# A change to a kernel

A Trainium2 kernel in raw Bass. Each change is traced through the code before it is run; then its result is given, and at the end why.

## The inputs

From the reference program:

~~~python
kernel_name = 'mk_recurrent_d2_jaxref_r8_d0f701'
~~~

The reference program's inputs, by name, type and shape:

~~~text
L0_attn_q: float32 [2, 1024, 256]
L0_attn_Wq: float32 [256, 2048]
L0_attn_bq: float32 [2048]
L0_attn_Wk: float32 [256, 128]
L0_attn_bk: float32 [128]
L0_attn_Wv: float32 [256, 128]
L0_attn_bv: float32 [128]
L0_attn_Wo: float32 [2048, 256]
L0_attn_bo: float32 [256]
L0_ffn_router_weight: float32 [64, 256]
L0_ffn_e_bias: float32 [64]
L0_ffn_w_gate: float32 [64, 256, 88]
L0_ffn_w_up: float32 [64, 256, 88]
L0_ffn_w_down: float32 [64, 88, 256]
L0_ffn_sh_gate: float32 [256, 88]
L0_ffn_sh_up: float32 [256, 88]
L0_ffn_sh_down: float32 [88, 256]
L1_attn_weight_qkv: float32 [384, 256]
L1_attn_weight_proj: float32 [256, 256]
L1_ffn_w_fc: float32 [1024, 256]
L1_ffn_w_proj: float32 [256, 1024]
~~~

## The kernel

This version passes the check below. Parts that the changes do not touch are left out, as marked.

~~~python
from contextlib import ExitStack
import concourse.bass as bass
from concourse import mybir
F32 = mybir.dt.float32
F16 = mybir.dt.float16
I32 = mybir.dt.int32
I16 = mybir.dt.int16
ACT = mybir.ActivationFunctionType
ALU = mybir.AluOpType
AX = mybir.AxisListType
P = 128
BATCH, SEQ, D = 2, 1024, 256
NTOK = BATCH * SEQ
NT = NTOK // P
KH = D // P
HQ, DH = 16, 128
NE, FF, TOPK, GROUPS, TOPG = 64, 88, 8, 8, 4
# ... lines 18 to 28 left out
GE = 16
NG = NE // GE
HT = NT // 2
BIG, SENTINEL = 3.0e38, -3.0e38
UNSEL = 256.0
A_BITS, A_BASE = 0x0FF0, 0x0F00
XR = 8
WG = 2
# ... lines 37 to 61 stand in the diff
FC = 4
PW = GT * P
ZW = D + 8
KV1 = NKV1 * HD1
LAST = NP - 1
AHEAD = 3
WSCALE = 256.0
QKV_PARTS = ((slice(0, REP1 * HD1), WSCALE * 0.5 / HD1 ** 0.5), (slice(REP1 * HD1, GS1), WSCALE))
def build(nc, q, router, Wkv, Wo, shared, sd, wgu_d, wdn_d, wqkv, wpo, wpo4, wfc, wpj, out):
# ... lines 71 to 76 left out
    with ExitStack() as ctx:
        def sb(name, shape, dt=F32):
            return ctx.enter_context(nc.sbuf_tensor(name, shape, dt))
        def sem(name):
            return ctx.enter_context(nc.semaphore(name))
        two = [ctx.enter_context(nc.psum_tensor(f"two{i}", [P, 1024], F32)) for i in range(4)]
        def bk_(i):
            return two[i // 2][:, (i % 2) * 512:(i % 2) * 512 + 512]
        x = sb("x", [P, NT, D])
        xr = sb("xr", [P, NT, D + NE])
# ... lines 87 to 93 stand in the diff
        wqT_lo = sb("wqT_lo", [P, KH, QKV1], F16)
        wpoT = sb("wpoT", [P, KH, D])
        wpoS = [sb(f"wpoS{i}", [P, D]) for i in range(2)]
        WoS = sb("WoS", [P, D])
        router_s = sb("router_s", [P, KH * NE + NE])
        rwT = router_s[:, 0:KH * NE].rearrange("p (k e) -> p k e", k=KH)
        eb_b = router_s[:, KH * NE:KH * NE + NE]
        shared_s = sb("shared_s", [P, 2 * KH * FF + D])
        sgu = shared_s[:, 0:2 * KH * FF].rearrange("p (m k f) -> p m k f", m=2, k=KH)
        bo_b = shared_s[:, 2 * KH * FF:2 * KH * FF + D]
        bks = sb("bks", [P, 1])
        ident = sb("ident", [P, P])
        ident16 = sb("ident16", [P, P], F16)
        ones = sb("ones", [P, P])
        ones16 = sb("ones16", [P, P], F16)
# ... lines 109 to 125 left out
        idxE = sb("idxE", [P, NE], I32)
        nmax = sb("nmax", [P, NT])
        rsum = sb("rsum", [P, NT])
        rinv = sb("rinv", [P, NT])
        A = sb("A", [P, 8192])
        xT = A[:, 0:4096].rearrange("p (t k n) -> p t k n", t=NT, k=KH)
        Wo_s = A[:, 4096:8192].rearrange("p (h n) -> p h n", h=HQ)
        sh_t = [A[0:FF, 5632 + 512 * i:6144 + 512 * i] for i in range(2)]
# ... lines 134 to 140 stand in the diff
        def f_te(at):
            return F[:, at:at + 1024].rearrange("p (t e) -> p t e", t=NT)
        s_sc, s_masked, s_rep = f_te(1024), f_te(3328), f_te(4352)
        s_w = s_sc
        t_hi1 = F[:, 2048:2304].rearrange("p (g j) -> p g j", j=4)
        t_lo1 = F[:, 2304:2560].rearrange("p (g j) -> p g j", j=4)
        t_hi2, t_m2, t_l2, t_lo2 = [F[:, 2560 + 128 * i:2688 + 128 * i].rearrange("p (g j) -> p g j", j=2)
                                    for i in range(4)]
        t_hi3, t_m3, t_l3, t_lo3 = [F[:, 3072 + 64 * i:3136 + 64 * i].rearrange("p (g j) -> p g j", j=1)
                                    for i in range(4)]
        H = F[:, 8128:9664].bitcast(F16)
# ... lines 152 to 154 left out
        hot_a = F[:, 9728:10752].bitcast(F16).rearrange("p (t a e) -> p t a e", a=SA, t=NT)
        hot_b = F[:, 10752:12800].bitcast(F16).rearrange("p (b t e) -> p b t e", b=SB, t=NT)
        Wkv_s = F[:, 12800:13314]
        bkc, bvc = Wkv_s[:, 512:513], Wkv_s[:, 513:514]
        Wk_s, Wv_s = [Wkv_s[:, 256 * i:256 * i + 256].rearrange("p (k n) -> p k n", k=KH) for i in range(2)]
        v_i = F[:, 13314:13826].bitcast(I16).rearrange("p (g t e) -> p g t e", g=NG, t=NT)
        a_i, b_i = [F[:, 13826 + 128 * i:13954 + 128 * i].bitcast(I16).rearrange("p (t e) -> p t e", t=NT) for i in range(2)]
        slot_m = F[:, 14082:14338].rearrange("p (b e) -> p b e", e=GE)
        slot_l = F[:, 14338:14402].bitcast(F16).rearrange("p (a b) -> p a b", a=SA)
        sdn = F[0:FF, 14402:14658]
        before16 = F[:, 14658:14722].bitcast(F16)
        tid, diag, empty = [F[:, 14722 + 16 * i:14738 + 16 * i] for i in range(3)]
        tid_i = F[:, 14770:14786].bitcast(I32)
        diag16 = F[:, 14786:14794].bitcast(F16)
        maskA, slotR, lnv = F[:, 14794:14802], F[:, 14802:14818], F[:, 14818:14834]
        wfc_s, wpj_s = F[:, 0:2048], F[:, 2048:4096]
        wqkv_s = F[:, 4096:4864].rearrange("p (k n) -> p k n", k=KH)
# ... lines 172 to 178 stand in the diff
            assert at[0] <= 10752, at
            return F[:, at[0] - n:at[0]]
        xh = [l1(GT * D).rearrange("p (q d) -> p q d", q=GT) for _ in range(2)]
        xT_hi, xT_lo = [l1(GT * D // 2).bitcast(F16).rearrange("p (k n) -> p k n", k=KH) for _ in range(2)]
        kv0 = [l1(2 * KV1).rearrange("p (g c) -> p g c", c=2 * HD1) for _ in range(2)]
        own = [l1(2 * KV1).rearrange("p (s g d) -> p s g d", s=2, d=HD1) for _ in range(2)]
        dkv = l1(2 * KV1).rearrange("p (g c) -> p g c", c=2 * HD1)
# ... lines 186 to 193 left out
        ring = [W[:, 1216 * r:1216 * r + 1216] for r in range(3)] + [F[:, 5376 + 1216 * r:6592 + 1216 * r] for r in range(2)]
        wgu = [w[:, 0:704].rearrange("p (e k n) -> p e k n", e=WG, k=KH) for w in ring]
        wdn = [w[0:FF, 704:1216].rearrange("p (e n) -> p e n", e=WG) for w in ring]
        xg = [W[:, 3648 + 320 * r:3968 + 320 * r] for r in range(7)] + [F[:, 7808:8128]]
# ... lines 198 to 205 left out
        wpj2 = W[:, 4096:4096 + FF1 // P * ZW // 2].bitcast(F16).rearrange("p (c n) -> p c n", n=ZW)
        sq = W[:, 5152:7200]
        hiT = [A[:, 1024 * i:1024 * i + 1024].bitcast(F16) for i in range(2)]
        loT = [A[:, 2048 + 1024 * i:3072 + 1024 * i].bitcast(F16) for i in range(2)]
# ... lines 210 to 219 left out
        ld_x = [sem(f"ld_x{c}") for c in range(4)]
        ld_w0 = sem("ld_w0")
        ld_kv = sem("ld_kv")
        ld_w1 = sem("ld_w1")
        ld_wo = sem("ld_wo")
        ld_w2 = sem("ld_w2")
        ld_sh = sem("ld_sh")
        ld_e = [sem(f"ld_e{r}") for r in range(WR)]
        consts, ident_ready, zero_ready = sem("consts"), sem("ident_ready"), sem("zero_ready")
        pool_seq = sem("pool_seq")
        wos_done = sem("wos_done")
        dve = sem("dve_seq")
        act = sem("act_seq")
        ln1_var, ln1_std, ln1_pow, rstd_ready, xn_ready, xn_stored, den_ready = [sem(n) for n in (
            "ln1_var", "ln1_std", "ln1_pow", "rstd_ready", "xn_ready", "xn_stored", "den_ready")]
        sc_ready, sig_ready = sem("sc_ready"), sem("sig_ready")
# ... lines 236 to 243 stand in the diff
        sgu_ps, stanh_ready, shT_ready, sdn_ps, sy_ready, acc_init = [sem(n) for n in (
            "sgu_ps", "stanh_ready", "shT_ready", "sdn_ps", "sy_ready", "acc_init")]
        xg_ld = [sem(f"xg_ld{r}") for r in range(XR)]
        xgT_ps, xgT_ready, gu_ps, gtanh_ready, h_ready, hT_ps, hT_ready, y_ps, y_ready = [sem(n) for n in (
# ... lines 248 to 255 stand in the diff
        scale_ready, qkv_ps, kv_ready1, own_ready, prod_ready, dif_ready, td_ready, tdv_ready, attT_ps, attT_ready, s1_ps, s1_used = [
            sem(n) for n in ("scale_ready", "qkv_ps", "kv_ready1", "own_ready", "prod_ready", "dif_ready", "td_ready",
                             "tdv_ready", "attT_ps", "attT_ready", "s1_ps", "s1_used")]
        cs_ps, wpj2_ready, wpo_ready, fc_ps, gelu_ready, sq_ready, sqsum_ready, zhalf_ready, hi_ready, lo_ready = [
            sem(n) for n in ("cs_ps", "wpj2_ready", "wpo_ready", "fc_ps", "gelu_ready", "sq_ready", "sqsum_ready",
                             "zhalf_ready", "hi_ready", "lo_ready")]
        v_in, root_ready = sem("v_in"), sem("root_ready")
        z_ps, ztanh_ready, zu_ready, out_ready, out_last, out_stored = [sem(n) for n in (
# ... lines 264 to 276 left out
        def q_cols(w, cols):
            return w[:, :, :].rearrange("p k (g c) -> p (k g) c", c=GS1)[:, :, cols]
        def root_cols(p):
            return slice(0 if p + 2 < NP else 2 * GT, 3 * GT if p >= 0 else 2 * GT)
        block = ctx.enter_context(nc.Block())
        @block.sync
        def _(sp):
# ... lines 284 to 288 left out
            sp.dma_start(A[:, 4096:8192], Wo).then_inc(ld_wo, 16)
# ... lines 290 to 311 left out
            for g in range(WR, NE // WG):
# ... lines 313 to 320 left out
                if g - WR == 13:
                    sp.wait_ge(slot_ps, NG)
# ... lines 323 to 335 left out
            for p in range(2, NP):
                load_acc(0, p)
                load_acc(1, p)
            for p in range(NP):
                if p < LAST:
                    sp.wait_ge(out_ready, p + 1)
                for q_ in range(GT):
                    t = p + NP * q_
# ... lines 344 to 348 left out
        def _(pool):
            step = [0]
            def then(ins):
                step[0] += 1
                ins.then_inc(pool_seq, 1)
                pool.wait_ge(pool_seq, step[0])
# ... lines 355 to 372 left out
            def root(c):
                cols = slice(4 * c, 4 * c + 4)
                pool.wait_ge(ln1_var, c + 1)
                pool.tensor_tensor(rstd[:, cols], lnv[:, cols], expo[:, 0:4], ALU.pow).then_inc(ln1_pow, 1)
# ... lines 377 to 402 left out
            pool.wait_ge(idxE_ready, 1)
# ... lines 404 to 407 left out
            for n in range(NE):
                if n + XR - 1 < NE:
                    if (n + XR - 1) % GE == 0:
                        pool.wait_ge(idxE_ready, (n + XR - 1) // GE + 1)
# ... lines 412 to 414 left out
                    pool.wait_ge(y_added[n % 2], 16 * (n // 2))
                pool.indirect_dma_start(out=acc_d[n % 2][:, :],
                                        out_offset=bass.IndirectOffsetOnAxis(ap=idxE[:, n:n + 1], axis=0),
                                        in_=ysb[n % YS], in_offset=None, compute_op=ALU.add)\
                    .then_inc(y_added[n % 2], 16)
            def total(p):
                pool.wait_ge(acc_ld[p], 32)
# ... lines 422 to 428 stand in the diff
                if p == 1:
                    pool.wait_ge(silu_first, 2)
                else:
                    pool.wait_ge(silu_ready, p - 1)
                pool.tensor_tensor(pair(x, p), pair(x, p), tg[p % 2], ALU.add).then_inc(x1_ready, 1)
            def weigh(p):
                pool.wait_ge(td_ready, p + 1)
# ... lines 436 to 447 left out
            for p in range(-AHEAD, NP):
                if p >= 0:
                    weigh(p)
                if 1 < p + AHEAD < NP:
# ... lines 452 to 455 left out
                if 0 < p + AHEAD < NP:
# ... lines 457 to 460 left out
        def _(sc):
            step = [0]
            def then(ins):
                step[0] += 1
                ins.then_inc(act, 1)
                sc.wait_ge(act, step[0])
# ... lines 467 to 474 left out
            def take_xT(t):
                sc.wait_ge(xT_ps, t + 1)
                sc.activation(xT[:, t, :, :], bk_(t % 2)[:, 0:D].rearrange("p (k n) -> p k n", k=KH), ACT.Copy)\
# ... lines 478 to 482 left out
            def sigmoid(h):
                sc.wait_ge(sc_ready, h + 1)
                sc.activation(s_sig[:, HT * h:HT * h + HT, :], s_sig[:, HT * h:HT * h + HT, :], ACT.Copy, bias=0.5, scale=0.5)\
# ... lines 486 to 497 left out
            def take_k(c):
                sc.wait_ge(kv_ps, 2 * c + 1)
                sc.activation(kT[:, 512 * c:512 * c + 512], bk_(4 + 2 * (c % 2)), ACT.Identity, bias=bks[:, 0:1],
                              scale=1.0 / DH).then_inc(kv_ready, 1)
            def take_vT(c):
                sc.wait_ge(kv_ps, 2 * c + 2)
                sc.activation(vT[:, 512 * c:512 * c + 512], bk_(5 + 2 * (c % 2)), ACT.Identity, bias=bvc, scale=1.0)\
# ... lines 505 to 512 stand in the diff
                    sc.activation(hot_a[:, t], hot_a[:, t], ACT.Copy, scale=tid[:, t:t + 1]).then_inc(tid_ready, 1)
            sc.wait_ge(bks_ready, 1)
            take_k(0)
            sigmoid(1)
            take_vT(0)
            take_k(1)
            take_vT(1)
# ... lines 520 to 524 left out
            number(0, 0, ACT_T // 2)
            take_vT(3)
            number(0, ACT_T // 2, ACT_T)
# ... lines 528 to 534 left out
            def shared_out(c, j):
                sc.wait_ge(sdn_ps, 2 * c + j + 1)
                t = SC * c + 2 * j
                sc.activation(xn[:, t:t + 2, :], bk_(0).rearrange("p (t d) -> p t d", t=2), ACT.Copy, scale=0.5)\
                    .then_inc(sy_ready, 1)
# ... lines 540 to 542 left out
            def take_positions():
                sc.wait_ge(pos_ps, 2)
                sc.activation(v_i[:, 1], pos(1).rearrange("p (e t) -> p t e", t=NT), ACT.Copy).then_inc(pos_act, 1)
                sc.activation(v_i[:, 2:4], bk_(0).rearrange("p (g e t) -> p g t e", g=2, t=NT), ACT.Copy).then_inc(pos_act, 1)
            def exps(t):
                sc.wait_ge(nmax_ready, t + 1)
                if t >= 2:
# ... lines 550 to 569 stand in the diff
                    sc.wait_ge(gu_ps, n - 1)
                sc.activation(xgT[n % 2], bk_(2)[:, 0:D].rearrange("p (k n) -> p k n", k=KH), ACT.Copy)\
                    .then_inc(xgT_ready, 1)
            def take_h(n):
                sc.wait_ge(hT_ps, n + 1)
                if n >= 2:
                    sc.wait_ge(y_ps, n - 1)
                sc.activation(hT[n % 2], hT_bank[n % 2], ACT.Copy).then_inc(hT_ready, 1)
            turn(0)
            for n in range(NE):
# ... lines 580 to 589 left out
                if n in DOWN_AT:
                    shared_out(*DOWN_AT[n])
                if n in UP_AT:
                    shared_gate(UP_AT[n])
                if n == START - 1:
                    exps(0)
                for step_ in beside(n):
                    attention_step(*step_)
                if n in NUMBER_AT:
                    g, half = NUMBER_AT[n]
                    number(g, ACT_T // 2 * half, ACT_T // 2 * (half + 1))
                if n == SUM_AT - 2:
                    sc.wait_ge(ld_w1, 32)
                    sc.wait_ge(slot_ps, NG)
                    for m, w in enumerate((wfc_s, wpj_s)):
                        sc.activation(tern_tmp, w, ACT.Abs,
                                      accum_out=gsum[:, m:m + 1]).then_inc(gsum_ready, 1)
                        sc.wait_ge(gsum_ready, m + 1)
                if n == SUM_AT:
                    sc.wait_ge(gw_ps, 1)
                    sc.activation(gwv[:, :], bk_(3)[:, 0:2], ACT.Copy, scale=1.0 / (FF1 * D)).then_inc(gw_ready, 1)
                if n == WAT:
                    sc.wait_ge(ld_w2, 48)
                    for cols, scale in QKV_PARTS:
# ... lines 614 to 622 stand in the diff
                    sc.wait_ge(acc_ready, p - 1)
                else:
                    sc.wait_ge(tot_first, p + 1)
                if p == 2:
                    sc.wait_ge(x1_first, 1)
                elif p > 2:
                    sc.wait_ge(x1_ready, p - 2)
                for q_ in range(GT):
                    t = p + NP * q_
                    sc.activation(tg[p % 2][:, q_, :], tot[:, t, :], ACT.Tanh, scale=half_rden[:, t:t + 1]).then_inc(gate_ready, 1)
            def high_x(p):
# ... lines 634 to 637 left out
                sc.activation(xT_hi, bk_(0).rearrange("p (k n) -> p k n", k=KH), ACT.Copy).then_inc(xT_hi_ready, 1)
            def take_kv(p):
# ... lines 640 to 644 left out
                sc.activation(kv0[p % 2], old, ACT.Copy, scale=kvscale[p % 2][:, 0:1])
                sc.activation(own[p % 2][:, 0], old[:, :, HD1:2 * HD1], ACT.Copy, scale=kvscale[p % 2][:, 0:1])\
# ... lines 647 to 652 left out
            def high(p, j):
                if p >= 2:
                    sc.wait_ge(z_ps, p - 1)
                sc.activation(hiT[p % 2][:, 512 * j:512 * j + 512], fc_bank(FC * p + j), ACT.Copy).then_inc(hi_ready, 1)
# ... lines 657 to 661 left out
            def hidden(p, j):
                if p < NP:
# ... lines 664 to 671 left out
            def take_attT(p):
                sc.wait_ge(attT_ps, p + 1)
                sc.activation(attT, bk_(6)[:, 0:3 * P].rearrange("p (k n) -> p k n", k=3), ACT.Copy).then_inc(attT_ready, 1)
# ... lines 675 to 681 left out
            for p in range(-AHEAD, NP):
                if 0 <= p + 1 < NP:
# ... lines 684 to 691 left out
                if p + AHEAD < NP:
                    gate(p + AHEAD)
                if 0 <= p + 1 < NP:
# ... lines 695 to 701 left out
        def _(ve):
            step = [0]
            def mark(ins):
                step[0] += 1
                ins.then_inc(dve, 1)
                return step[0]
            def then(ins):
                ve.wait_ge(dve, mark(ins))
            def inverse(c):
                cols = slice(4 * c, 4 * c + 4)
                y = rstd[:, cols]
# ... lines 713 to 715 left out
                else:
                    ve.wait_ge(ln1_pow, c)
                    then(ve.tensor_tensor(lnt[:, cols], y, y, ALU.mult))
                    then(ve.scalar_tensor_tensor(out=lnt[:, cols], in0=lnt[:, cols], scalar=-0.5, in1=lnv[:, cols], op0=ALU.mult,
                                                 op1=ALU.mult))
                    then(ve.scalar_tensor_tensor(out=y, in0=lnt[:, cols], scalar=1.5, in1=y, op0=ALU.add, op1=ALU.mult))
                ve.scalar_tensor_tensor(out=nmr[:, cols], in0=mv[:, cols, 0], scalar=-1.0, in1=y, op0=ALU.mult, op1=ALU.mult)\
# ... lines 723 to 737 left out
            ve.tensor_scalar(bks[:, :], bkc, 1.0 / DH, None, ALU.mult).then_inc(bks_ready, 1)
# ... lines 739 to 749 left out
            def route(h):
                ts = slice(HT * h, HT * h + HT)
# ... lines 752 to 789 left out
                    last = mark(ve.match_replace(s_rep[:, t, :], mx8[:, t, :], s_masked[:, t, :], BIG))
                ve.wait_ge(dve, last)
            def select(g0, g1):
                es = slice(GE * g0, GE * g1)
                then(ve.tensor_scalar(sel16[:, es, :], s_rep[:, :, es].rearrange("p t e -> p e t"), BIG / 2, None, ALU.is_ge))
                ve.tensor_tensor_scan(cum16[:, es, :].rearrange("p e t -> p (e t)"), keep16[:, es, :].rearrange("p e t -> p (e t)"),
                                      sel16[:, es, :].rearrange("p e t -> p (e t)"), 0.0, ALU.mult, ALU.add).then_inc(sel_ready, 1)
# ... lines 797 to 802 stand in the diff
                cols = slice(D // 4 * i, D // 4 * i + D // 4)
                ve.tensor_reduce(WoS[:, cols], Wo_s.rearrange("p h n -> p n h")[:, cols, :], AX.X, ALU.add).then_inc(wos_done, 1)
            def top(t):
                ve.wait_ge(sc_ps, t + 1)
                ve.tensor_reduce(nmax[:, t:t + 1], two[2][:, :], AX.X, ALU.max, negate=True).then_inc(nmax_ready, 1)
# ... lines 808 to 831 stand in the diff
                mark(ve.tensor_scalar(flat_g(a_i), flat_g(v_i[:, g]), A_BITS, None, ALU.bitwise_and))
                then(ve.tensor_scalar(flat_g(b_i), flat_g(v_i[:, g]), SB - 1, None, ALU.bitwise_and))
            def hot_high(g):
                for a in range(SA):
                    ins = ve.tensor_scalar(hot_a[:, :, a, :], a_i, float(SB * a + A_BASE), None, ALU.is_equal)
                ins.then_inc(hot_a_ready, 1)
            def hot_low(b0, b1):
                for b in range(b0, b1):
                    ve.tensor_scalar(hot_b[:, b].rearrange("p t e -> p (t e)"), flat_g(b_i), float(b), None, ALU.is_equal)
            def number(g):
                ve.wait_ge(hot_a_ready, g + 1)
                for t in range(ACT_T, NT):
# ... lines 844 to 863 left out
            def take_indices(g):
                ve.wait_ge(idx_ps, g + 1)
                got = slot_out(g)[:, 0:GE]
                then(ve.tensor_scalar(empty[:, :], got, 0.5, trash[:, 0:1], ALU.is_lt, ALU.mult))
                ve.scalar_tensor_tensor(out=idxE[:, GE * g:GE * g + GE], in0=got, scalar=-1.0, in1=empty[:, :],
                                        op0=ALU.add, op1=ALU.add).then_inc(idxE_ready, 1)
            ve.wait_ge(pos_ps, 1)
            then(ve.tensor_copy(v_i[:, 0], pos(0).rearrange("p (e t) -> p t e", t=NT)))
            masks(0)
# ... lines 873 to 884 stand in the diff
            shared_product(0)
            def weights_sum():
                ve.wait_ge(sig_ready, 2)
                then(ve.scalar_tensor_tensor(out=s_w, in0=s_rep, scalar=BIG / 2, in1=s_sig, op0=ALU.is_ge, op1=ALU.mult))
                then(ve.tensor_reduce(den[:, :], s_w, AX.X, ALU.add))
                then(ve.tensor_scalar(den[:, :], den[:, :], 1e-20, None, ALU.add))
                then(ve.tensor_scalar(den[:, :], den[:, :], 1.0 / ROUTE_SCALE, None, ALU.mult))
                then(ve.reciprocal(rden[:, :], den[:, :]))
                ve.tensor_scalar(half_rden[:, :], rden[:, :], 0.5, None, ALU.mult).then_inc(den_ready, 1)
            def shared_weighed(t0, t1):
                ve.wait_ge(sy_ready, NT // 2)
# ... lines 896 to 904 left out
            def thresholds():
                ve.wait_ge(gw_ready, 1)
# ... lines 907 to 909 left out
            def ternarise(m, c):
# ... lines 911 to 913 left out
                ins = ve.scalar_tensor_tensor(out=to, in0=w, scalar=thr[:, m:m + 1], in1=tern_tmp[:, 0:FF1], op0=ALU.is_gt,
                                              op1=ALU.subtract)
                ins.then_inc(tern_ready, 1)
                ve.wait_ge(tern_ready, 2 * m + c + 1)
            def low_weights():
                ve.wait_ge(wq_hi_ready, 2)
                for cols, scale in QKV_PARTS:
                    ve.scalar_tensor_tensor(out=q_cols(wqT_lo, cols), in0=q_cols(wqkv_s, cols), scalar=scale,
                                            in1=q_cols(wqT_hi, cols), op0=ALU.mult, op1=ALU.subtract).then_inc(wq_lo_ready, 1)
# ... lines 923 to 927 left out
            for n in range(NE):
# ... lines 929 to 936 left out
                if n in PRODUCT_AT:
                    shared_product(PRODUCT_AT[n])
                if n in HOT_AT:
                    later_table(*HOT_AT[n])
                if n in SPREAD_AT:
                    spread_slots(SPREAD_AT[n])
                if n in TAKE_AT:
                    take_indices(TAKE_AT[n])
# ... lines 945 to 948 left out
                if n == START - 1:
                    top(0)
                for step_ in beside(n):
                    attention_step(*step_)
# ... lines 953 to 960 left out
            def centre_weights():
                ve.wait_ge(cs_ps, 1)
                ve.memset(wpj2[:, :, D:D + 1], 1.0)
                ve.scalar_tensor_tensor(out=wpj2[:, :, 0:D], in0=wpjT[:, :, :], scalar=float(FF1),
                                        in1=bk_(2)[:, 0:D].unsqueeze(1).to_broadcast([P, FF1 // P, D]), op0=ALU.mult,
                                        op1=ALU.subtract).then_inc(wpj2_ready, 1)
# ... lines 967 to 977 left out
            def first_gated(p):
                ve.wait_ge(tot_first, p + 1)
                then(ve.tensor_tensor(pair(s0, p), pair(s0, p), pair(tot, p), ALU.mult))
# ... lines 981 to 983 left out
            def silu(p):
# ... lines 985 to 987 left out
                ve.scalar_tensor_tensor(out=tg[p % 2], in0=tg[p % 2], scalar=1.0, in1=pair(s0, p), op0=ALU.add, op1=ALU.mult)\
                    .then_inc(silu_ready if p >= 2 else silu_first, 1)
            def moments(p):
# ... lines 991 to 994 left out
                for q_ in range(GT):
                    last = mark(ve.bn_stats(st1[:, q_, :], x[:, p + NP * q_, :]))
# ... lines 997 to 1002 left out
                ve.wait_ge(dve, step[0])
# ... lines 1004 to 1009 left out
            def normalise(p):
                if p >= 2:
                    ve.wait_ge(xT1_ps, p - 1)
                for q_ in range(GT):
                    ve.tensor_scalar(xh[p % 2][:, q_, :], x[:, p + NP * q_, :], mv1[:, q_, 0:1], ny[:, GT + q_:GT + q_ + 1],
                                     ALU.subtract, ALU.mult).then_inc(xh_ready, 1)
# ... lines 1016 to 1020 left out
            def low_x(p):
                ve.wait_ge(xT_hi_ready, p + 1)
                ve.tensor_tensor(xT_lo, bk_(0).rearrange("p (k n) -> p k n", k=KH), xT_hi, ALU.subtract)\
                    .then_inc(xT_lo_ready, 1)
            def products(p):
# ... lines 1026 to 1030 left out
                last = mark(ve.scalar_tensor_tensor(out=dkv, in0=new[:, :, REP1 * HD1:GS1], scalar=scale, in1=kv0[p % 2],
                                                    op0=ALU.mult, op1=ALU.subtract))
# ... lines 1033 to 1040 left out
            def low(p, j):
# ... lines 1042 to 1046 left out
                cols = slice(512 * j, 512 * j + 512)
                ve.tensor_tensor(loT[p % 2][:, cols], fc_bank(n), hiT[p % 2][:, cols], ALU.subtract).then_inc(lo_ready, 1)
# ... lines 1049 to 1053 left out
            def spreads(p):
# ... lines 1055 to 1059 left out
                ve.scalar_tensor_tensor(out=nv[:, 2 * GT:3 * GT], in0=st3[:, 1, :], scalar=EPS_Q, in1=msq[:, :],
                                        op0=ALU.add, op1=ALU.subtract).then_inc(v_in, 1)
# ... lines 1062 to 1077 left out
                for q_ in range(GT):
                    ve.scalar_tensor_tensor(out=zu[:, q_, :], in0=bk_(6)[:, D * q_:D * q_ + D],
                                            scalar=zhalf[p % 2][:, q_:q_ + 1], in1=zu[:, q_, :], op0=ALU.mult, op1=ALU.mult)\
                        .then_inc(s1_used, 1)
            def close():
                for q_ in range(GT):
                    ve.wait_ge(s1_used, GT * LAST + q_ + 1)
# ... lines 1085 to 1093 stand in the diff
            for p in range(-AHEAD, NP):
                if 0 <= p + 1 < NP:
                    low_x(p + 1)
                if p >= 0:
                    sum_squares(p)
                if 0 <= p + 2 < NP:
                    moments(p + 2)
                if p == -2:
# ... lines 1102 to 1104 left out
                if 0 <= p + 1 < NP:
# ... lines 1106 to 1110 left out
                if 0 <= p + 2 < NP:
                    normalise(p + 2)
                if 0 <= p + 1 < NP:
# ... lines 1114 to 1120 left out
                if p + AHEAD < NP:
# ... lines 1122 to 1124 left out
                if 0 <= p + 1 < NP:
# ... lines 1126 to 1128 left out
                if 0 <= p + 1 < NP:
# ... lines 1130 to 1132 left out
        def _(pe):
# ... lines 1134 to 1154 left out
            def turn_v(c):
                pe.wait_ge(kv_ready, 2 * c + 2)
                if c >= 2:
                    pe.wait_ge(v_ready, c - 1)
                for t in range(4):
                    at = P * (4 * c + t)
                    ins = pe.transpose(bk_(c % 2)[:, P * t:P * t + P], vT[:, at:at + P], ident[:, :])
                ins.then_inc(vt_ps, 1)
            def keys(c):
                if c >= 2:
                    pe.wait_ge(kv_ready, 2 * (c - 1) - 1)
# ... lines 1166 to 1168 left out
                ins.then_inc(kv_ps, 1)
            def values(c):
                if c >= 2:
                    pe.wait_ge(kv_ready, 2 * (c - 1))
# ... lines 1173 to 1175 left out
                ins.then_inc(kv_ps, 1)
# ... lines 1177 to 1184 left out
            def shared_down(c, j):
                pe.wait_ge(shT_ready, c + 1)
                if 2 * c + j:
                    pe.wait_ge(sy_ready, 2 * c + j)
# ... lines 1189 to 1193 left out
            def positions(g0, g1):
                es = slice(GE * g0, GE * g1)
# ... lines 1196 to 1198 left out
            def slots(g):
                pe.wait_ge(hot_ready, g + 1)
                pe.wait_ge(tid_ready, ACT_T * (g + 1))
# ... lines 1202 to 1214 left out
            values(1)
            turn_v(0)
            keys(2)
            values(2)
            turn_v(1)
            pe.wait_ge(sel_ready, 1)
            pe.wait_ge(tanh_ready, 2)
# ... lines 1222 to 1232 stand in the diff
                pe.wait_ge(sel_ready, 2)
                pe.wait_ge(v_ready, 4)
                positions(1, 2)
                positions(2, 4).then_inc(pos_ps, 1)
            def score(t):
                if t:
                    pe.wait_ge(probs_ready, t)
                else:
                    pe.wait_ge(shT_ready, NT // SC)
                for h in range(2):
                    at = (ORDER[t] // NP) * SEQ + 512 * h
                    rows = slice(P * ORDER[t], P * ORDER[t] + P)
                    ins = pe.matmul(two[2][:, 512 * h:512 * h + 512], vT[:, rows], kT[:, at:at + 512],
                                    start=True, stop=True)
# ... lines 1247 to 1285 stand in the diff
                    pe.wait_ge(xgT_ready, n)
                for k in range(KH):
                    ins = pe.transpose(bk_(2)[:, P * k:P * k + P],
                                       xg[n % XR][:, P * k:P * k + P], ident[:, :])
                ins.then_inc(xgT_ps, 1)
            def up(n):
                pe.wait_ge(xgT_ready, n + 1)
# ... lines 1293 to 1309 left out
            pe.wait_ge(idxE_ready, 1)
            turn(0)
            for n in range(NE):
# ... lines 1313 to 1317 left out
                if n == SUM_AT:
                    pe.wait_ge(gsum_ready, 2)
                    pe.wait_ge(y_ready, n - 2)
                    pe.matmul(bk_(3)[:, 0:2], ones[:, :], gsum[:, :], start=True, stop=True).then_inc(gw_ps, 1)
                    pe.wait_ge(gw_ready, 1)
# ... lines 1323 to 1327 left out
                if n in DOWN_AT:
                    shared_down(*DOWN_AT[n])
                if n in UP_AT:
                    shared_up(UP_AT[n])
                if n in SLOTS_AT:
                    slots(SLOTS_AT[n])
                if n in TURN_AT:
                    indices(TURN_AT[n])
                if n == START - 1:
                    score(0)
                for step_ in beside(n):
                    attention_step(*step_)
            turn_h(NE - 1)
            for n in range(NE - 2, NE):
                down(n)
            pe.wait_ge(tern_ready, 4)
            pe.wait_ge(xgT_ready, NE)
# ... lines 1345 to 1353 stand in the diff
                if p:
                    pe.wait_ge(xT_lo_ready, p)
                for q_ in range(GT):
                    for k in range(KH):
                        at = PW * k + P * q_
                        ins = pe.transpose(bk_(0)[:, at:at + P], xh[p % 2][:, q_, P * k:P * k + P], ident[:, :])
                ins.then_inc(xT1_ps, 1)
            def qkv(p):
# ... lines 1362 to 1364 left out
                for q_, cols, width in ((1, slice(0, QKV1), GS1), (0, slice(QKV1, 512), 2 * HD1)):
                    i = 0
                    for k in range(KH):
                        for part, w in ((xT_hi, wqT_hi), (xT_lo, wqT_hi), (xT_hi, wqT_lo)):
                            rhs = w[:, k, :].rearrange("p (g c) -> p g c", c=GS1)[:, :, GS1 - width:GS1]
                            ins = pe.matmul(bk_(1)[:, cols], part[:, k, P * q_:P * q_ + P], rhs, start=(i == 0), stop=(i == 5))
# ... lines 1371 to 1400 left out
            def down1(p, j):
# ... lines 1402 to 1405 left out
                for q_ in range(GT):
                    for c in (2 * j, 2 * j + 1):
                        at = PW * c + P * q_
                        for part in (hiT, loT):
                            pe.matmul(z_bank(q_)[:, 0:D + 1], part[p % 2][:, at:at + P], wpj2[:, c, 0:D + 1],
                                      start=(c == 0 and part is hiT), stop=(c == FF1 // P - 1 and part is loT))
# ... lines 1412 to 1416 left out
            pe.wait_ge(wq_hi_ready, 2)
            pe.wait_ge(wq_lo_ready, 2)
            pe.wait_ge(s0_ready, NT)
            pe.wait_ge(wpj2_ready, 1)
            for p in range(-1, NP):
                if p + 1 < NP:
# ... lines 1423 to 1426 left out
                if p + 1 < NP:
# ... lines 1428 to 1432 left out
                if p + 1 < NP:
# ... lines 1434 to 1445 left out
    both = _np.stack([a["L0_ffn_w_gate"], a["L0_ffn_w_up"]], 2)
# ... lines 1447 to 1461 left out
def kernel(**inputs):
# ... lines 1463 to 1472 left out
    out = nc.dram_tensor("out_0", (BATCH, SEQ, D), F32, kind="ExternalOutput").ap()
# ... lines 1474 to 1476 left out
~~~

## The check

Each version is built for the chip and then run in the instruction-level simulator with its race detector on. The run must end, and the outputs must be finite and agree with the reference within bounds. A version can fail by a data race, a semaphore race, a deadlock, NaN or inf, wrong values, a read of memory that it has not written, or a refusal by the build. The simulator fills memory that was never written with NaN and refuses most reads of bytes that still belong to an earlier tile. The race detector takes semaphore waits and drains, with what follows from them, as order. Queue order serves between TensorE's matmuls and transposes, except in the row-tile case below; on another engine it does not order a compute instruction's write after an earlier compute instruction's read, whatever the distance. It also counts as data races, when nothing orders them, two engines on one PSUM bank and 32-partition quadrant, reads included; two matmuls from different row tiles of one tiling mode into one bank and quadrant; and two Pool instructions in which different Q7 cores both read or both write the same 16 partitions, the cores being counted from each operand's start partition. A wait on an engine's compute instruction covers its earlier compute instructions. Most reads of SBUF or PSUM bytes last written under another tensor's name are refused, padding included.

## Change 1, to the kernel above

~~~diff
--- before.py
+++ after.py
@@ -37,25 +37,25 @@
 WR = 5
 YS = 4
 STEPS = 4
-START = 19
-LATE = 2
-BESIDE = (NT - LATE) * STEPS
-ACT_T = 10
+START = 17
+BESIDE = NT * STEPS
+ACT_T = 8
 SUM_AT, TERN_AT = 34, (38, 44, 50, 56)
 ZW0 = 544
 SC = 4
-DOWN_AT = {1: (0, 0), 2: (0, 1), 6: (1, 0), 7: (1, 1), 11: (2, 0), 12: (2, 1), 16: (3, 0), 17: (3, 1)}
-UP_AT = {3: 1, 8: 2, 13: 3}
-PRODUCT_AT = {4: 1, 9: 2, 14: 3}
+DOWN_AT = {1: (0, 0), 2: (0, 1), 5: (1, 0), 6: (1, 1), 9: (2, 0), 10: (2, 1), 13: (3, 0), 14: (3, 1)}
+UP_AT = {3: 1, 7: 2, 11: 3}
+PRODUCT_AT = {4: 1, 8: 2, 12: 3}
 POS_AT = 1
-HOT_AT = {2: (1, 0), 3: (1, 1), 4: (1, 2), 7: (2, 0), 8: (2, 1), 9: (2, 2), 12: (3, 0), 13: (3, 1), 14: (3, 2)}
-NUMBER_AT = {2: (1, 0), 3: (1, 1), 7: (2, 0), 8: (2, 1), 12: (3, 0), 13: (3, 1)}
-SLOTS_AT, SPREAD_AT, TURN_AT, TAKE_AT = {5: 1, 10: 2, 15: 3}, {6: 1, 11: 2, 16: 3}, {7: 1, 12: 2, 17: 3}, {8: 1, 13: 2, 18: 3}
+HOT_AT = {2: (1, 0), 3: (1, 1), 4: (1, 2), 7: (2, 0), 8: (2, 1), 9: (2, 2), 13: (3, 0), 14: (3, 1), 15: (3, 2)}
+NUMBER_AT = {2: (1, 0), 3: (1, 1), 7: (2, 0), 8: (2, 1), 13: (3, 0), 14: (3, 1)}
+SLOTS_AT, SPREAD_AT, TURN_AT, TAKE_AT = {6: 1, 12: 2, 17: 3}, {7: 1, 13: 2, 18: 3}, {8: 1, 14: 2, 19: 3}, {9: 1, 15: 2, 20: 3}
 DEN_AT, WEIGH_AT = 10, (18, 20, 22, 24)
 NP = NT // 2
 GT = 2
 WAT = 41
-ORDER = [p + NP * i for p in range(NP) for i in range(2)]
+ORDER = [NP * b + 2 * p + i for p in range(NP // 2) for b in range(BATCH) for i in range(2)]
+UW = 2 * P
 def beside(n):
     done, now = (n - START) * BESIDE // (NE - START), (n + 1 - START) * BESIDE // (NE - START)
     return [(k // STEPS, k % STEPS) for k in range(max(done, 0), max(now, 0))]
@@ -87,7 +87,7 @@
         xn, s_sig = xr[:, :, 0:D], xr[:, :, D:D + NE]
         kT = sb("kT", [P, NTOK])
         vT = sb("vT", [P, NTOK])
-        v = sb("v", [P, NT, DH])
+        v_hi, v_lo = [sb(n, [P, NT, DH], F16) for n in ("v_hi", "v_lo")]
         wfcT = sb("wfcT", [P, KH, FF1], F16)
         wpjT = sb("wpjT", [P, FF1 // P, D], F16)
         wqT_hi = sb("wqT_hi", [P, KH, QKV1], F16)
@@ -134,7 +134,7 @@
         sh_a = A[0:FF, 6656:7168]
         sh_h = [A[0:FF, 7168 + 512 * i:7680 + 512 * i] for i in range(2)]
         probs = [A[:, 1024 * i:1024 * i + 1024] for i in range(2)]
-        probT = [A[:, 2048 + 1024 * i:3072 + 1024 * i].rearrange("p (i j) -> p i j", i=8) for i in range(2)]
+        pT_hi, pT_lo = [A[:, 2048 + 1024 * i:3072 + 1024 * i].bitcast(F16).rearrange("p (i j) -> p i j", i=8) for i in range(2)]
         s0 = A[:, 4096:8192].rearrange("p (t d) -> p t d", t=NT)
         F = sb("F", [P, 14848])
         zero = F[:, 0:ZW0]
@@ -172,7 +172,7 @@
         wpo4_s = F[:, 10752:11776]
         tern_tmp = F[:, 8704:10752]
         acc1 = F[:, 10752:14848].rearrange("p (t d) -> p t d", t=NT)
-        oT = [F[:, 8128 + 128 * i:8256 + 128 * i] for i in range(2)]
+        oT = [F[:, 8128 + UW * i:8128 + UW * i + UW] for i in range(2)]
         at = [0]
         def l1(n):
             at[0] += n
@@ -236,8 +236,8 @@
         tot_first, silu_first, x1_first = sem("tot_first"), sem("silu_first"), sem("x1_first")
         xT_ps, xT_ready, logits_ps, tanh_ready, bks_ready = [sem(n) for n in (
             "xT_ps", "xT_ready", "logits_ps", "tanh_ready", "bks_ready")]
-        kv_ps, kv_ready, vt_ps, v_ready, gsum_ready, gw_ps, gw_ready, tern_ready, wq_hi_ready, wq_lo_ready = [sem(n) for n in (
-            "kv_ps", "kv_ready", "vt_ps", "v_ready", "gsum_ready", "gw_ps", "gw_ready", "tern_ready", "wq_hi_ready", "wq_lo_ready")]
+        kv_ps, kv_ready, vt_ps, v_hi_ready, v_ready, gsum_ready, gw_ps, gw_ready, tern_ready, wq_hi_ready, wq_lo_ready = [sem(n) for n in (
+            "kv_ps", "kv_ready", "vt_ps", "v_hi_ready", "v_ready", "gsum_ready", "gw_ps", "gw_ready", "tern_ready", "wq_hi_ready", "wq_lo_ready")]
         sel_ready, pos_ps, pos_act, hot_a_ready, tid_ready, hot_ready, slot_ps, slot_l_ready, idx_ps, idxE_ready = [
             sem(n) for n in ("sel_ready", "pos_ps", "pos_act", "hot_a_ready", "tid_ready", "hot_ready", "slot_ps", "slot_l_ready",
                              "idx_ps", "idxE_ready")]
@@ -248,8 +248,8 @@
             "xgT_ps", "xgT_ready", "gu_ps", "gtanh_ready", "h_ready", "hT_ps", "hT_ready", "y_ps", "y_ready")]
         y_added = [sem(f"y_added{i}") for i in range(2)]
         acc_ld = [sem(f"acc_ld{i}") for i in range(NP)]
-        sc_ps, nmax_ready, probs_ready, pT_ps, pT_act, pT_dve, o_ps, oT_ready, wo_ps, s0_ready = [sem(n) for n in (
-            "sc_ps", "nmax_ready", "probs_ready", "pT_ps", "pT_act", "pT_dve", "o_ps", "oT_ready", "wo_ps", "s0_ready")]
+        sc_ps, nmax_ready, probs_ready, pT_ps, pT_hi_ready, pT_lo_ready, o_ps, oT_ready, wo_ps, s0_ready = [sem(n) for n in (
+            "sc_ps", "nmax_ready", "probs_ready", "pT_ps", "pT_hi_ready", "pT_lo_ready", "o_ps", "oT_ready", "wo_ps", "s0_ready")]
         acc_ready, gated_ready, gate_ready, silu_ready, x1_ready, xh_ready, xT1_ps, xT_hi_ready, xT_lo_ready = [
             sem(n) for n in ("acc_ready", "gated_ready", "gate_ready", "silu_ready", "x1_ready", "xh_ready", "xT1_ps",
                              "xT_hi_ready", "xT_lo_ready")]
@@ -422,7 +422,7 @@
                 then(pool.tensor_tensor(pair(tot, p), pair(tot, p), pair(acc1, p), ALU.add))
                 pool.tensor_tensor(pair(tot, p), pair(tot, p), pair(xn, p), ALU.add).then_inc(acc_ready, 1)
             def gated(p):
-                pool.wait_ge(s0_ready, 2 * p + 2)
+                pool.wait_ge(s0_ready, NT)
                 pool.wait_ge(acc_ready, p - 1)
                 pool.tensor_tensor(pair(s0, p), pair(s0, p), pair(tot, p), ALU.mult).then_inc(gated_ready, 1)
             def add_gated(p):
@@ -505,8 +505,8 @@
                     .then_inc(kv_ready, 1)
             def take_v(c):
                 sc.wait_ge(vt_ps, c + 1)
-                sc.activation(v[:, 4 * c:4 * c + 4, :], bk_(c % 2).rearrange("p (t d) -> p t d", t=4), ACT.Copy)\
-                    .then_inc(v_ready, 1)
+                sc.activation(v_hi[:, 4 * c:4 * c + 4, :], bk_(c % 2).rearrange("p (t d) -> p t d", t=4), ACT.Copy)\
+                    .then_inc(v_hi_ready, 1)
             def number(g, t0, t1):
                 sc.wait_ge(hot_a_ready, g + 1)
                 for t in range(t0, t1):
@@ -550,20 +550,26 @@
                     sc.wait_ge(pT_ps, 2 * (t - 1))
                 sc.activation(probs[t % 2], two[2][:, :], ACT.Exp, bias=nmax[:, t:t + 1], scale=1.0,
                               accum_out=rsum[:, t:t + 1]).then_inc(probs_ready, 1)
+            def high_probs(t, h):
+                sc.wait_ge(pT_ps, 2 * t + h + 1)
+                if t >= 2:
+                    sc.wait_ge(o_ps, t // 2)
+                sc.activation(pT_hi[:, 4 * h:4 * h + 4, P * (t % 2):P * (t % 2) + P], bk_(0).rearrange("p (i j) -> p i j", i=4), ACT.Copy)\
+                    .then_inc(pT_hi_ready, 1)
+            def take_oT(u):
+                sc.wait_ge(o_ps, u + 1)
+                if u >= 2:
+                    sc.wait_ge(wo_ps, 2 * u - 2)
+                sc.activation(oT[u % 2], bk_(1)[:, 0:UW], ACT.Copy).then_inc(oT_ready, 1)
             def attention_step(t, step):
                 if step == 0:
-                    sc.wait_ge(pT_ps, 2 * t + 1)
-                    if t >= 2:
-                        sc.wait_ge(o_ps, t - 1)
-                    sc.activation(probT[t % 2][:, 0:4, :], bk_(0).rearrange("p (i j) -> p i j", i=4), ACT.Copy)\
-                        .then_inc(pT_act, 1)
-                elif step == 2 and t + 1 < NT:
-                    exps(t + 1)
-                elif step == 3:
-                    sc.wait_ge(o_ps, t + 1)
-                    if t >= 2:
-                        sc.wait_ge(wo_ps, t - 1)
-                    sc.activation(oT[t % 2], bk_(1)[:, 0:P], ACT.Copy).then_inc(oT_ready, 1)
+                    if t % 2 == 0 and t:
+                        take_oT(t // 2 - 1)
+                    high_probs(t, 0)
+                elif step == 2:
+                    high_probs(t, 1)
+                    if t + 1 < NT:
+                        exps(t + 1)
             def turn(n):
                 sc.wait_ge(xgT_ps, n + 1)
                 if n >= 2:
@@ -614,9 +620,7 @@
                         sc.activation(q_cols(wqT_hi, cols), q_cols(wqkv_s, cols), ACT.Copy, scale=scale).then_inc(wq_hi_ready, 1)
                     sc.activation(wpoT[:, :, :], wpoT[:, :, :], ACT.Copy, scale=0.5).then_inc(wpo_ready, 1)
             take_h(NE - 1)
-            for t in range(NT - LATE, NT):
-                for step_ in range(STEPS):
-                    attention_step(t, step_)
+            take_oT(NT // 2 - 1)
             sc.activation(warm[:, :], warm[:, :], ACT.Gelu)
             def gate(p):
                 if p >= 2:
@@ -797,6 +801,10 @@
             route(0)
             route(1)
             select(0, 1)
+            def low_v(c):
+                ve.wait_ge(v_hi_ready, c + 1)
+                ve.tensor_tensor(v_lo[:, 4 * c:4 * c + 4, :], bk_(c % 2).rearrange("p (t d) -> p t d", t=4),
+                                 v_hi[:, 4 * c:4 * c + 4, :], ALU.subtract).then_inc(v_ready, 1)
             def head_sum(i):
                 if i == 0:
                     ve.wait_ge(ld_wo, 16)
@@ -808,24 +816,30 @@
             def take_projected(t):
                 ve.wait_ge(wo_ps, t + 1)
                 u = ORDER[t]
-                then(ve.scalar_tensor_tensor(out=s0[:, u, :], in0=bk_(1)[:, 0:D], scalar=rinv[:, t:t + 1], in1=bo_b,
+                then(ve.scalar_tensor_tensor(out=s0[:, u, :], in0=bk_(1)[:, D * (1 - t % 2):D * (1 - t % 2) + D], scalar=rinv[:, t:t + 1], in1=bo_b,
                                              op0=ALU.mult, op1=ALU.add))
                 ve.tensor_scalar(s0[:, u, :], s0[:, u, :], rden[:, u:u + 1], None, ALU.mult).then_inc(s0_ready, 1)
+            def low_probs(t, h):
+                ve.wait_ge(pT_hi_ready, 2 * t + h + 1)
+                cols = slice(P * (t % 2), P * (t % 2) + P)
+                ve.tensor_tensor(pT_lo[:, 4 * h:4 * h + 4, cols], bk_(0).rearrange("p (i j) -> p i j", i=4),
+                                 pT_hi[:, 4 * h:4 * h + 4, cols], ALU.subtract).then_inc(pT_lo_ready, 1)
             def attention_step(t, step):
                 if step == 0:
-                    if t:
-                        take_projected(t - 1)
-                elif step == 1 and t + 1 < NT:
-                    top(t + 1)
+                    low_probs(t, 0)
+                elif step == 1:
+                    if t + 1 < NT:
+                        top(t + 1)
                 elif step == 2:
-                    ve.wait_ge(pT_ps, 2 * t + 2)
-                    if t >= 2:
-                        ve.wait_ge(o_ps, t - 1)
-                    ve.tensor_copy(probT[t % 2][:, 4:8, :], bk_(0).rearrange("p (i j) -> p i j", i=4)).then_inc(pT_dve, 1)
+                    low_probs(t, 1)
+                    if t % 2 == 0 and t:
+                        take_projected(t - 2)
                 elif step == 3:
                     ve.wait_ge(probs_ready, t + 1)
                     then(ve.tensor_scalar(rsum[:, t:t + 1], rsum[:, t:t + 1], 2.0, None, ALU.mult))
                     then(ve.reciprocal(rinv[:, t:t + 1], rsum[:, t:t + 1]))
+                    if t % 2 == 0 and t:
+                        take_projected(t - 1)
             def flat_g(a):
                 return a.rearrange("p t e -> p (t e)")
             def masks(g):
@@ -873,12 +887,15 @@
             hot_high(0)
             hot_low(0, SB)
             number(0)
+            low_v(0)
+            low_v(1)
             head_sum(0)
-            head_sum(1)
             spread_slots(0)
             take_indices(0)
-            head_sum(2)
-            head_sum(3)
+            low_v(2)
+            low_v(3)
+            for i in range(1, 4):
+                head_sum(i)
             select(1, NG)
             ve.wait_ge(ld_sh, 2 * 16)
             ve.tensor_scalar(bo_b, bo_b, 0.5, None, ALU.mult)
@@ -1085,9 +1102,7 @@
                     ve.tensor_tensor(x[:, LAST + NP * q_, :], x[:, LAST + NP * q_, :], zu[:, q_, :], ALU.add)\
                         .then_inc(out_last, 1)
             centre_weights()
-            for t in range(NT - LATE, NT):
-                for step_ in range(STEPS):
-                    attention_step(t, step_)
+            take_projected(NT - 2)
             take_projected(NT - 1)
             first_total(0)
             first_gated(0)
@@ -1222,11 +1237,11 @@
             positions(0, 1).then_inc(pos_ps, 1)
             keys(3)
             values(3)
-            turn_v(2)
-            turn_v(3)
             pe.wait_ge(kv_ready, 8)
             slots(0)
             indices(0)
+            turn_v(2)
+            turn_v(3)
             pe.wait_ge(ld_sh, 2 * 16)
             shared_up(0)
             def later_positions():
@@ -1247,39 +1262,45 @@
                 ins.then_inc(sc_ps, 1)
             def turn_probs(t, h):
                 pe.wait_ge(probs_ready, t + 1)
-                if h:
-                    pe.wait_ge(pT_act, t + 1)
-                elif t:
-                    pe.wait_ge(pT_dve, t)
+                if t or h:
+                    pe.wait_ge(pT_lo_ready, 2 * t + h)
+                else:
+                    pe.wait_ge(sy_ready, NT // 2)
                 for i in range(4):
                     ins = pe.transpose(bk_(0)[:, P * i:P * i + P], probs[t % 2][:, 512 * h + P * i:512 * h + P * i + P],
                                        ident[:, :])
                 ins.then_inc(pT_ps, 1)
             def project0(t):
-                pe.wait_ge(oT_ready, t + 1)
+                pe.wait_ge(oT_ready, t // 2 + 1)
                 if t == 0:
                     pe.wait_ge(wos_done, 4)
-                pe.matmul(bk_(1)[:, 0:D], oT[t % 2], WoS[:, :], start=True, stop=True).then_inc(wo_ps, 1)
+                pe.matmul(bk_(1)[:, D * (1 - t % 2):D * (1 - t % 2) + D], oT[t // 2 % 2][:, P * (t % 2):P * (t % 2) + P], WoS[:, :],
+                          start=True, stop=True).then_inc(wo_ps, 1)
+            def attend(u):
+                pe.wait_ge(pT_lo_ready, 4 * u + 4)
+                if u:
+                    pe.wait_ge(s0_ready, 2 * u)
+                else:
+                    pe.wait_ge(idxE_ready, NG)
+                for i in range(8):
+                    k = (ORDER[2 * u] // NP) * NP + i
+                    for v, pT in ((v_hi, pT_hi), (v_hi, pT_lo), (v_lo, pT_hi)):
+                        ins = pe.matmul(bk_(1)[:, 0:UW], v[:, k, :], pT[:, i, :], start=(i == 0 and v is v_hi and pT is pT_hi),
+                                        stop=(i == 7 and v is v_lo))
+                ins.then_inc(o_ps, 1)
             def attention_step(t, step):
                 if step == 0:
                     turn_probs(t, 0)
-                    if t:
+                elif step == 1:
+                    if t % 2 == 0 and t:
+                        project0(t - 2)
                         project0(t - 1)
-                elif step == 1 and t + 1 < NT:
-                    score(t + 1)
+                    if t + 1 < NT:
+                        score(t + 1)
                 elif step == 2:
                     turn_probs(t, 1)
-                elif step == 3:
-                    pe.wait_ge(pT_act, t + 1)
-                    pe.wait_ge(pT_dve, t + 1)
-                    if t:
-                        pe.wait_ge(s0_ready, t)
-                    else:
-                        pe.wait_ge(idxE_ready, NG)
-                    for i in range(8):
-                        ins = pe.matmul(bk_(1)[:, 0:P], v[:, (ORDER[t] // NP) * NP + i, :], probT[t % 2][:, i, :], start=(i == 0),
-                                        stop=(i == 7))
-                    ins.then_inc(o_ps, 1)
+                elif t % 2:
+                    attend(t // 2)
             def turn(n):
                 pe.wait_ge(xg_ld[n % XR], 16 * (n // XR + 1))
                 if n:
@@ -1345,9 +1366,7 @@
             for c in range(FF1 // P):
                 ins = pe.matmul(bk_(2)[:, 0:D], ones16[:, :], wpjT[:, c, :], start=(c == 0), stop=(c == FF1 // P - 1))
             ins.then_inc(cs_ps, 1)
-            for t in range(NT - LATE, NT):
-                for step_ in range(STEPS):
-                    attention_step(t, step_)
+            project0(NT - 2)
             project0(NT - 1)
             def turn_x(p):
                 pe.wait_ge(xh_ready, GT * p + GT)
~~~

### Trace

1. Hunks in order.
- Constants: `START` 19→17, `LATE` removed, `BESIDE` = 64, `ACT_T` 8, new `*_AT` tables, new `ORDER`, `UW` = 256.
- `v` becomes `v_hi`, `v_lo` (F16).
- `probT` becomes `pT_hi` (A 2048:3072) and `pT_lo` (A 3072:4096), each [P, 8, 256] F16.
- `oT` grows to F 8128:8384 and 8384:8640.
- New semaphores `v_hi_ready`, `pT_hi_ready`, `pT_lo_ready`.
- Pool `gated` waits `s0_ready >= NT`.
- Scalar `take_v` writes `v_hi`; new `high_probs`, `take_oT`; the late loop becomes `take_oT(7)`.
- Vector: new `low_v`, `low_probs`; `take_projected` reads bank 1 by halves; `low_v` calls placed around `take_indices(0)`; the tail is two `take_projected`.
- PE: `turn_v(2)`, `turn_v(3)` move behind `indices(0)`; `turn_probs`, `project0` changed; new `attend`; the tail is two `project0`.

2. Schedule. `beside(n)` gives k from (n−17)·64//47. n=17: k=0; n=18: k=1; n=19: k=2,3; n=20: k=4; n=63: k=62,63. All 64 steps run inside the loop. `ORDER` = 0,1,8,9,2,3,10,11,…,14,15, so both tiles of pair u share a batch and `k = (ORDER[2 * u] // NP) * NP + i` serves both. `v_hi` plus `v_lo` take 8192 bytes per partition, as `v` did.

3. The `v` chain. `turn_v(c)` waits `v_ready >= c-1`, now raised by `low_v(c-2)`, which waits `v_hi_ready`; both readers of bank c%2 finish before the overwrite, and Scalar reads before Vector. Can the vector stream block the PE? Vector runs `number(0)`, `low_v(0)`, `low_v(1)`, `spread_slots(0)`, `take_indices(0)`, `low_v(2)`. PE runs `slots(0)`, `indices(0)`, then `turn_v(2)` (needs `low_v(0)`) and `turn_v(3)` (needs `low_v(1)`). Those two precede everything that waits on `slots(0)`, so the printed lines hold no cycle. The `take_v` call sites, the bank of `slot_out` and the body of `shared_up` are left out.

4. Bank 0 in attention. `turn_probs(t,h)` waits `pT_lo_ready >= 2t+h`, i.e. the previous `low_probs`, which waited the previous `high_probs`. For (0,0) the wait `sy_ready >= 8` covers all eight `shared_out` reads; `take_positions` reads bank 0 near n=1, before `exps(0)` on Scalar, and `probs_ready >= 1` covers it. Counts: `pT_ps` reaches 2t+h+1 at (t,h); the last `attend(7)` needs `pT_lo_ready >= 32`, reached at (15,1).

5. `pT_hi`, `pT_lo` reuse. `high_probs(2,0)` waits `o_ps >= 1`, so `attend(0)` has read both; t=3 writes the other column half under the same wait; t=14 waits 7. `low_probs` inherits this through `pT_hi_ready`. All 8×256 columns are written by t=2u, 2u+1 before `pT_lo_ready >= 4u+4`. F16 matmul operands from SBUF with 256 fp32 output columns fit one bank; `start` is true only for i=0 with (`v_hi`, `pT_hi`).

6. Bank 1. `attend(u)` writes 0:256 after `s0_ready >= 2u`. `take_oT(u)` reads after `o_ps >= u+1`. `project0(2u)` waits `oT_ready >= u+1` and writes 256:512; `project0(2u+1)` writes 0:256. `take_projected(2u)` waits only `wo_ps >= 2u+1` and reads 256:512 of bank 1. Can that read overlap `project0(2u+1)` in the same bank? The Trainium skill, PSUM — Partial Sum Buffer, states that a different address in the same bank and quadrant still collides.
 In the loop, for t=2: PE runs `project0(0)`, `project0(1)` at (2,1), then `turn_probs(2,1)` at (2,2). Vector at (2,2) runs `low_probs(2,1)` first, waiting `pT_hi_ready >= 6`, which follows `pT_ps >= 6`, raised after both projections in PE order. So `take_projected(0)` follows `project0(1)`. The same chain holds up to t=14 (`pT_hi_ready >= 30`, covering `project0(12)`, `project0(13)`). The loop is closed.

7. The tail has no such chain. PE: `ins.then_inc(cs_ps, 1)`, `project0(14)`, `project0(15)`; both wait `oT_ready >= 8`, so they issue back to back. Vector: `centre_weights()` waits `cs_ps >= 1`, raised before both projections; then `take_projected(14)` waits `wo_ps >= 15`, raised by `project0(14)`. Its read of `bk_(1)[:, 256:512]` has no order with `project0(15)`, which writes `bk_(1)[:, 0:256]` on all 128 partitions and waits on no vector semaphore. Two engines on one bank and quadrant, unordered, on every schedule.

8. First write of `oT[0]`. `take_oT(0)` runs at (2,0), k=8: (n−17)·64//47 is 6 at n=22 and 8 at n=23, so n=23. F 8128:8384 lies inside `H` (8128:9664), whose views are left out. The write follows `o_ps >= 1`, hence `idxE_ready >= NG` in `attend(0)`, hence `take_indices(3)` and the whole slot work. `oT[1]` ends at 8640, below `tern_tmp` at 8704. `take_oT(u)` waits `wo_ps >= 2u-2`, covering `project0(2u-4)` and `project0(2u-3)`, the readers of that buffer.

9. Group 3 now overlaps attention: `slots(3)` n=17, spread n=18, `indices(3)` n=19, `take_indices(3)` n=20. Does `attend(0)` wait on something later? It is k=7, at n=22, after n=20. Does PE `slots(3)` share a bank with `score(0)` (n=16, banks 4,5) or `turn_probs(0,0)` (n=17, bank 0)? Its banks are left out; the wait in `attend(0)` guards bank 1 only. Not decidable from the printed lines.

10. Table rewrites. `hot_high(2)` at n=7 follows `slots(1)` at n=6; `hot_high(3)` at n=13 follows `slots(2)` at n=12. `later_table` is left out. Vector order at n=7 is HOT then SPREAD, and `slots(1)` needs only group 1 work from n=2 to 4, so no cycle appears.

11. `s0` and `rinv`. `take_projected(0)` at (2,2) reads `rinv[:, 0]` from (0,3); `take_projected(1)` reads `rinv[:, 1]` from (1,3); the tail reads those of (14,3), (15,3). `s0` overlays `sh_t`, `sh_h` in A; the first write at k=10 (n=25) follows `sy_ready >= 8` through `turn_probs(0,0)`. `first_gated` follows both tail projections on Vector; Pool `gated` waits all 16. `attend(1)` needs `s0_ready >= 2`, raised at vector (3−1,3), which needs only `probs_ready >= 3` and `wo_ps >= 2`, both earlier.

12. Values. Probabilities lie in [0,1] before normalisation, so F16 holds them; the three-term product drops only lo·lo, about 2^-22 relative.

13. Weighing. Steps 3 to 6, 8 and 11 close on printed waits. Steps 9 and 10 rest on omitted lines and could give an earlier race or a hang, but nothing printed shows one. Step 7 is certain on every schedule that reaches the tail: the vector read in `take_projected(14)` and the matmul of `project0(15)` share bank 1 with no ordering wait. The forecast is a PSUM bank data race.

Verdict before the run: it fails with a data race (chance of passing: 4 in 100).

### Result

The version failed with a data race.

~~~text
PsumBankConflict: PSUM bank conflict (core 0): DVE READ(two0) and the earlier PE WRITE(two0) both use PSUM bank 1, partitions 0-31, and nothing orders them: the earlier instruction is PE instruction #963 and engine DVE is only synchronized with PE instructions through #962.
Prior Instruction I-5876 :  PE Matmult wait:S[oT_ready]>=8 out=[dt.float32@two0_set+512:[[1024, 128], [1, 256]]] in=[dt.float32@WoS_set:[[256, 128], [1, 256]], dt.float32@F_set+8512:[[14848, 128], [1, 128]]] start_tensor_calc=True stop_tensor_calc=True tile_size=(128, 128) tile_position=(0, 0)  update:S[wo_ps]++1
Current Instruction I-3550 : DVE TensorScalarPtr wait:S[wo_ps]>=15 out=[dt.float32@A_set+7680:[[8192, 128], [1, 256]]] in=[dt.float32@two0_set+768:[[1024, 128], [1, 256]], dt.float32@rinv_set+14:[[16, 128], [1, 1]], dt.float32@shared_s_set+352:[[608, 128], [1, 256]]] op0=AluOpType.mult reverse0=False op1=AluOpType.add reverse1=False apply_transpose=False is_tensor_scalar_addr=False is_scalar_tensor_tensor=True is_tensor_tensor_scan=False negate_second_output=False  update:S[dve_seq]++1
~~~

## Trying a fix

Step 7 found this. `take_projected(14)`, waiting `wo_ps >= 15`, reads `two0` from column 768; PE instruction #963, `project0(15)`, writes from 512, both in bank 1. The tail line `take_projected(NT - 2)` needs both projections finished, as `low_probs` ensures in the loop.

~~~diff
--- before.py
+++ after.py
@@ -1103,4 +1103,5 @@
                         .then_inc(out_last, 1)
             centre_weights()
+            ve.wait_ge(wo_ps, NT)
             take_projected(NT - 2)
             take_projected(NT - 1)
~~~

`wo_ps` reaches 16 only when `project0(15)` completes, so neither tail read can meet a projection. No cycle arises: both projections wait for `oT_ready >= 8`, which needs no tail vector work. The same loop pairs were already ordered, and later PE work waits `s0_ready >= NT`. What remains is a fault in the omitted later code or wrong values from the new `ORDER`, neither visible in the printed lines, so passing is likely. Chance of passing: 90 in 100.

The patched version passed the check.

The run confirms that `ve.wait_ge(wo_ps, NT)` removes the reported conflict and that no other fault the check reports lay behind it; the patched version was not run on a chip. The patch cures the fault. It gives up only the unsafe overlap of `take_projected(14)` with `project0(15)`. A wait for `s0_ready >= NT - 1` on the PE before `project0(NT - 1)` would order the pair the other way round; that was not run.

## Why change 1 failed

The Trainium skill, PSUM — Partial Sum Buffer, gives the rule: two engines on one bank and quadrant collide even on disjoint columns. Before the change, one projection stood in bank 1 at a time, so `t + 1` named the last PE write there. On a chip an overlap would raise `PSUM_COLLISION` and mostly give the reader wrong data, by the same page (not run).

The trace in hindsight. Step 7 decided it, and it holds. Steps 3, 9 and 10, and in part step 8, rested on left-out lines (`take_v` call sites, banks of `slots`, `later_table`, views of `H`). The patched version adds one wait only and passes, so those doubts hide no fault that the check reports.

To carry over. When a change packs two matmul outputs into column halves of one PSUM bank, on the same quadrants, check that the reader of the first half is ordered against the second matmul as well. Check the calls after the loop separately, since an order inherited from other waits in the loop body may be missing there.
